# A change to a kernel

A Trainium2 kernel in raw Bass for eight cores. Each change is traced through the code before it is run; then its result is given, and at the end why.

## The inputs

From the reference program:

~~~python
kernel_name = 'mk_xattn_seq_d1_seqx_r8_f6de38'
~~~

The reference program's inputs, by name, type and shape, before any split over the cores:

~~~text
x: float32 [32, 56, 512]
ctx_4096: float32 [32, 1500, 512]
mask_BxS2_ik0: int32 [32, 1500]
L0_xattn_Wq: float32 [512, 512]
L0_xattn_bq: float32 [512]
L0_xattn_Wk: float32 [512, 512]
L0_xattn_bk: float32 [512]
L0_xattn_Wv: float32 [512, 512]
L0_xattn_bv: float32 [512]
L0_xattn_Wo: float32 [512, 512]
L0_xattn_bo: float32 [512]
L0_xattn_ln_g: float32 [512]
L0_xattn_ln_b: float32 [512]
~~~

## The kernel

This version passes the check below. Parts that the changes do not touch are left out, as marked.

~~~python
from contextlib import ExitStack
import concourse.bass as bass
from concourse import mybir
F32 = mybir.dt.float32
F32R = mybir.dt.float32r
I32 = mybir.dt.int32
ALU = mybir.AluOpType
ACT = mybir.ActivationFunctionType
AX = mybir.AxisListType
P = 128
B_ALL, L, S, D = 32, 56, 1500, 512
CORES = 8
B = B_ALL // CORES
NH, HD = 32, 16
KT = D // P
NG = 4
T = B * NG
SC = 125
NCH = S // SC
NP = 6
SP_ = S // NP
NQ = 3
SQ = S // NQ
NV = 3
NR = 3
DH = D // 2
NJ = 4
PW = 2 * L
HW = NJ * PW
NX = B * L
NT = 2
TR = NX // NT
SH = 4
NSH = NCH // SH
NPR = 6
KR = 96
EPS = 1e-5
MASKED = -3.0e38
FLOOR = -1.0e38
N_CONST = P + 4 + 3 * KT
def build_program(nc, ctxT, maskT, xT, x_rows, wqT, wkT, wvT, woT, constants, bo, ln_g, ln_b, out):
    with ExitStack() as ctx:
        def sb(name, shape, dt=F32):
            return ctx.enter_context(nc.sbuf_tensor(name + "_sb", shape, dt))
        def psum(name, shape):
            return ctx.enter_context(nc.psum_tensor(name, shape, F32))
        def sem(name):
            return ctx.enter_context(nc.semaphore(name))
        kk = sb("kk", [P, NJ, S], F32R)
        k_hi = sb("k_hi", [P, S], F32R)
        k_lo = sb("k_lo", [P, S], F32R)
        p_ring = sb("p_ring", [P, NPR, NCH, PW])
        v_sb = sb("v_sb", [P, NCH, D])
        q_nat = sb("q_nat", [P, 2, NG, B, L], F32R)
        q32 = sb("q32", [P, NG, NJ, L])
        qt = sb("qt", [P, 2, NJ, 2, L], F32R)
        p_sum = sb("p_sum", [P, 2, NJ, PW])
        m3 = sb("m3", [P, 2, 3], F32R)
        ident_r = sb("ident_r", [P, PW], F32R)
        o_rec = sb("o_rec", [P, L])
        o_odd = sb("o_odd", [P, L])
        att = sb("att", [P, NG, NX])
        ones = sb("ones", [P, 2, 32])
        const_sb = sb("const", [P, N_CONST])
        ident = const_sb[:, 0:P]
        head_mask = const_sb[:, P:P + 2]
        even_mask, odd_mask = const_sb[:, P + 2:P + 3], const_sb[:, P + 3:P + 4]
        bq_sb, bk_sb, bv_sb = (const_sb[:, at:at + KT] for at in range(P + 4, N_CONST, KT))
        eps = sb("eps", [P, 1])
        first_root = sb("first_root", [P, 1])
        stats = sb("stats", [P, NT, 6])
        mv = sb("mv", [P, NT, 2])
        std = sb("std", [P, NT])
        rstd = sb("rstd", [P, NT])
        nmean = sb("nmean", [P, 1])
        c_hi = sb("c_hi", [P, KT, S], F32R)
        c_lo = sb("c_lo", [P, KT, S], F32R)
        wk_hi = sb("wk_hi", [P, NG, KT, P], F32R)
        wk_lo = sb("wk_lo", [P, NG, KT, P], F32R)
        wv_hi = sb("wv_hi", [P, 2, KT, DH], F32R)
        wv_lo = sb("wv_lo", [P, 2, KT, DH], F32R)
        with ExitStack() as pieces:
            raw = pieces.enter_context(nc.sbuf_tensor("raw_sb", [P, NR, KT, SP_], F32))
# ... lines 84 to 86 left out
        stage = p_ring[:, :, :, :].rearrange("p r c n -> p (r c n)")
        x_raw = stage[:, 0:KT * NX].rearrange("p (k n) -> p k n", k=KT)
        at = KT * NX
        wq_raw = stage[:, at:at + KT * D].rearrange("p (k n) -> p k n", k=KT)
        at += KT * D
# ... lines 92 to 97 left out
        c_stage = v_flat[:, 6 * D:6 * D + NR * KT * SP_].rearrange("p (r k n) -> p r k n", r=NR, k=KT)
        q_raw = att
        q_flat = q_nat[:, :, :, :, :].rearrange("p s g b l -> p (s g b l)").bitcast(F32)
        wo_hi, wo_lo = (w[:, :, :, :].rearrange("p g k n -> p (g k n)").rearrange("p (g n) -> p g n", g=NG)
                        for w in (wk_hi, wk_lo))
        att_hi, att_lo = (w[:, 0].rearrange("p k n -> p (k n)")[:, 0:NG * NX].rearrange("p (g n) -> p g n", g=NG)
                          for w in (wv_hi, wv_lo))
        y = q_flat[:, 0:NT * D].rearrange("p (i n) -> p i n", i=NT)
# ... lines 106 to 108 left out
        ps_v = psum("ps_v", [P, 512])
        ps_rows = psum("ps_rows", [P, NQ, 512])
        ps_keys = [psum(f"ps_keys{i}", [P, 512]) for i in range(2)]
        ps_o = psum("ps_o", [P, 512])
        m_raw = ps_rows[:, 0, 504:506]
        q_banks = [ps_rows[:, 0], ps_rows[:, 1], ps_rows[:, 2], ps_keys[0]]
        out_banks = [ps_k, ps_v]
        wk_loaded = [sem(f"wk_loaded{i}") for i in range(2)]
# ... lines 117 to 147 left out
        q_lo_ready = sem("q_lo_ready")
        mask_ready = sem("mask_ready")
        qt_ready = sem("qt_ready")
        kproj_done = sem("kproj_done")
        k_hi_ready = sem("k_hi_ready")
        k_lo_ready = sem("k_lo_ready")
        vproj_done = sem("vproj_done")
        v_ready = sem("v_ready")
        rows_done = sem("rows_done")
        raw_max_ready = sem("raw_max_ready")
        max_hi_ready = sem("max_hi_ready")
        max_ready = sem("max_ready")
        max_turned = sem("max_turned")
        max_row_ready = sem("max_row_ready")
        keys_done = sem("keys_done")
        exp_done = sem("exp_done")
        sum_ready = sem("sum_ready")
        tree_step = sem("tree_step")
        tail_sum_ready = sem("tail_sum_ready")
        pv_done = sem("pv_done")
        rec_ready = sem("rec_ready")
        odd_ready = sem("odd_ready")
        even_ready = sem("even_ready")
        att_ready = sem("att_ready")
        wo_hi_ready = sem("wo_hi_ready")
        wo_lo_ready = sem("wo_lo_ready")
        att_hi_ready = sem("att_hi_ready")
        att_lo_ready = sem("att_lo_ready")
        xb_ready = sem("xb_ready")
        out_done = sem("out_done")
        y_ready = sem("y_ready")
        stats_ready = sem("stats_ready")
        mv_ready = sem("mv_ready")
        std_ready = sem("std_ready")
        rstd_ready = sem("rstd_ready")
        nmean_ready = sem("nmean_ready")
        yn_ready = sem("yn_ready")
        yg_ready = sem("yg_ready")
        y_first_ready = sem("y_first_ready")
        y_last_ready = sem("y_last_ready")
        LAST = T - 1
        LO_V = (0, 1, 3, 5)
        def piece(b, i):
            return c_stage[:, i - NR] if b == 0 and i >= NR else raw[:, i % NR]
        def piece_loaded(b, i):
            if b == 0:
                return (stage_loaded[i - NR], 16) if i >= NR else (raw_loaded[i], 16)
            return raw_loaded[i % NR], (2 * b + i // NR) * 16
        def low_split(b, i):
            if b == 0:
                if i in LO_V:
                    return c_lo_ready_v, LO_V.index(i) + 1
                return c_lo_ready, (2, 4).index(i) + 1
            return c_lo_ready, 2 + (b - 1) * NP + i + 1
        def parts(t):
            if t == 0:
                return ("k", 0), ("k", 1), ("v", 0), ("k", 2), ("v", 1), ("v", 2)
            return ("k", 0), ("k", 1), ("k", 2), ("v", 0), ("v", 1), ("v", 2)
        def part_bank(t, kind, i):
            return (ps_k, ps_v)[parts(t).index((kind, i)) % 2]
        def bank_taken(t, kind, i):
            n = parts(t).index((kind, i))
            if n < 2 and t == 0:
                return None
            u, (was, j) = (t, parts(t)[n - 2]) if n >= 2 else (t - 1, parts(t - 1)[n + 4])
            return (k_lo_ready, u * NQ + j + 1) if was == "k" else (v_ready, u * NV + j + 1)
        def last_sum(j, i):
            if (j, i) in ((2, 2), (3, 1)):
                return p_sum[0:SC, LAST % 2, j]
            return p_sum[0:SC, (LAST + 1) % 2, ((2, 0), (3, 0), (3, 2)).index((j, i))]
        def key_bank(n):
            return ps_keys[n % 2] if n < NJ * T * NSH - 1 else out_banks[0]
        block = ctx.enter_context(nc.Block())
        @block.sync
        def _(sp):
            def load_piece(b, i):
                if b:
                    before, j = (0, i) if b == 1 and i < NR else divmod(b * NP + i - NR, NP)
                    sp.wait_ge(c_hi_ready, before * NP + j + 1)
                    sp.wait_ge(*low_split(before, j))
                sp.dma_start(piece(b, i), ctxT[b, i]).then_inc(piece_loaded(b, i)[0], 16)
            def load_queries(b):
                sp.wait_ge(qt_ready, b * NG)
                for j in range(NJ):
                    for s, half in enumerate((0, 0, 1)):
                        sp.dma_start(q32[32 * s:32 * s + 32, :, j],
                                     q_nat[32 * j:32 * j + 32, half, :, b].bitcast(F32)).then_inc(q32_loaded, 16)
            def load_keys(t, j):
                sp.wait_ge(k_lo_ready, (t + 1) * NQ)
                if t:
                    sp.wait_ge(keys_done, ((t - 1) * NJ + j + 1) * NSH)
                rows = slice(32 * j, 32 * j + 32)
                sp.dma_start(kk[0:32, j].bitcast(F32), k_hi[rows].bitcast(F32)).then_inc(kk_loaded[j], 16)
                sp.dma_start(kk[32:64, j].bitcast(F32), k_lo[rows].bitcast(F32)).then_inc(kk_loaded[j], 16)
                sp.dma_start(kk[64:96, j].bitcast(F32), k_hi[rows].bitcast(F32)).then_inc(kk_loaded[j], 16)
                if t % NG == 0 and t:
                    mask_row(t // NG, j)
            def mask_row(b, j):
                sp.dma_start(kk[KR:KR + 1, j].bitcast(F32),
                             kk[100 + b:101 + b, 0].bitcast(F32)).then_inc(mask_row_loaded[j], 16)
# ... lines 248 to 272 left out
            for t in range(1, T):
                b, g = divmod(t, NG)
                if g == NG - 1 and b < B - 1:
                    load_queries(b + 1)
                    load_piece(b + 1, 3)
                    load_piece(b + 1, 4)
                load_keys(t, 0)
                load_keys(t, 1)
                if g == NG - 1 and b < B - 1:
                    load_piece(b + 1, 5)
                load_keys(t, 2)
                load_keys(t, 3)
                if g == 0 and b < B - 1:
                    sp.wait_ge(kk_loaded[NJ - 1], 48 * (t + 1))
                    for i in range(NR):
                        load_piece(b + 1, i)
                if t == (B - 1) * NG:
# ... lines 290 to 293 left out
                    sp.wait_ge(q32_loaded, (B - 1) * 12 * 16)
                    sp.dma_start(y[0:TR], x_rows.rearrange("(i p) n -> p i n", p=TR)).then_inc(x_in, 16)
                    sp.dma_start(g_out, ln_g.partition_broadcast(P)).then_inc(ln_loaded, 16)
            sp.wait_ge(qt_ready, T)
            sp.dma_start(b_out, ln_b.partition_broadcast(P)).then_inc(ln_loaded, 16)
            for i, ready in ((0, y_first_ready), (1, y_last_ready)):
                sp.wait_ge(ready, 1)
                sp.dma_start(out[i * TR:(i + 1) * TR], y[0:TR, i]).then_inc(out_stored, 16)
            sp.wait_ge(out_stored, 16 * NT)
        @block.tensor
        def _(pe):
            def project_q():
                pe.wait_ge(x_loaded, 16)
                pe.wait_ge(wq_loaded, 16)
                for g in range(NG):
                    for k in range(KT):
                        mm = nc.tensor.matmul(q_banks[g][:, 0:NX], wq_raw[:, k, g * P:(g + 1) * P],
                                              x_raw[:, k], start=(k == 0), stop=(k == KT - 1))
                    mm.then_inc(qproj_done, 1)
            def project_k(t, q, steps=range(KT)):
                b, g = divmod(t, NG)
# ... lines 315 to 330 left out
                if steps[-1] == KT - 1:
                    mm.then_inc(kproj_done, 1)
            def project_v(t, first, end):
                g = t % NG
                h = g // 2
                for step in range(first, end):
                    n, c, k = step // 8, step // 4 % 2, step % 4
                    if step % 8 == 0:
                        if t == 0 and n == 0:
                            pe.wait_ge(wv_lo_ready, 1)
                        if t == 2 and n == 0:
                            pe.wait_ge(wv_lo_last_ready, 1)
                        if bank_taken(t, "v", n):
                            pe.wait_ge(*bank_taken(t, "v", n))
                    at = ((g % 2) * 2 * NV + 2 * n + c) * SC
                    keys = slice(at, at + SC)
                    bank = part_bank(t, "v", n)[0:SC, c * DH:(c + 1) * DH]
                    hi, lo = c_hi[:, k, keys], c_lo[:, k, keys]
                    nc.tensor.matmul(bank, hi, wv_hi[:, h, k], start=(k == 0), stop=False)
                    nc.tensor.matmul(bank, hi, wv_lo[:, h, k], start=False, stop=False)
                    mm = nc.tensor.matmul(bank, lo, wv_hi[:, h, k], start=False, stop=(k == KT - 1))
                    if step % 8 == 7:
                        mm.then_inc(vproj_done, 1)
            def score_rows(u):
                t, j = divmod(u, NJ)
# ... lines 356 to 365 left out
                for c in range(NQ):
                    mm = nc.tensor.matmul(ps_rows[0:PW, c, 0:SQ], q, kk[0:KR + 1, j, c * SQ:(c + 1) * SQ],
                                          start=True, stop=True)
                mm.then_inc(rows_done, 1)
            def turn_max(u):
                pe.wait_ge(max_ready, u + 1)
                nc.tensor.matmul(ps_rows[0:3, 0, 0:PW], m3[0:PW, u % 2], ident_r[0:PW],
                                 start=True, stop=True).then_inc(max_turned, 1)
            def score_keys(u, i):
                t, j = divmod(u, NJ)
                n = u * NSH + i
                if i == 0:
                    pe.wait_ge(max_row_ready, u + 1)
                if n == NJ * T * NSH - 1:
                    pe.wait_ge(y_ready, 1)
                elif n >= 2:
                    pe.wait_ge(exp_done, n - 1)
                q = qt[0:KR + 3, t % 2, j].rearrange("p h l -> p (h l)")
                for c in range(SH):
                    at = (i * SH + c) * SC
                    mm = nc.tensor.matmul(key_bank(n)[0:SC, c * PW:(c + 1) * PW], kk[0:KR + 3, j, at:at + SC], q,
                                          start=True, stop=True)
                mm.then_inc(keys_done, 1)
            def times_v(t, i=None):
                g = t % NG
                if i is None:
                    pe.wait_ge(exp_done, (t + 1) * NJ * NSH)
                else:
                    pe.wait_ge(exp_done, ((t + 1) * NJ - 1) * NSH + i + 1)
                if i is None or i == 0:
                    if t:
                        pe.wait_ge(att_ready, t)
                    if g % 2 == 0:
                        pe.wait_ge(v_ready, (t + 2) * NV)
                    elif t == LAST:
                        pe.wait_ge(v_ready, T * NV)
                for c in range(NCH) if i is None else range(i * SH, (i + 1) * SH):
                    for j in range(NJ):
                        at = g * P + 32 * j
                        nc.tensor.matmul(
                            ps_o[32 * j:32 * j + 32, 0:PW], v_sb[0:SC, c, at:at + 32],
                            p_ring[0:SC, (t * NJ + j) % NPR, c],
                            start=(c == 0), stop=(c == NCH - 1), skip_group_check=True)
            def add_sums(j, sums, first=True, last=True):
                for h in range(2):
                    mm = nc.tensor.matmul(
                        ps_o[32 * j:32 * j + 32, PW:PW + L], ones[0:SC, h], sums[:, h * L:(h + 1) * L],
                        start=(first and h == 0), stop=(last and h == 1), skip_group_check=True)
                return mm
            def denominators(t):
                pe.wait_ge(sum_ready, (t + 1) * NJ)
                for j in range(NJ):
                    mm = add_sums(j, p_sum[0:SC, t % 2, j])
                mm.then_inc(pv_done, 1)
            def last_denominators_first():
                pe.wait_ge(tail_sum_ready, 4)
                pe.wait_ge(sum_ready, LAST * NJ + 1)
                add_sums(0, p_sum[0:SC, LAST % 2, 0])
                add_sums(1, p_sum[0:SC, LAST % 2, 1])
                add_sums(2, last_sum(2, 0), last=False)
                add_sums(3, last_sum(3, 0), last=False)
                add_sums(2, last_sum(2, 2), first=False)
            def last_denominators_rest():
                pe.wait_ge(sum_ready, LAST * NJ + 2)
                add_sums(3, last_sum(3, 1), first=False, last=False)
                pe.wait_ge(sum_ready, LAST * NJ + 3)
                add_sums(3, last_sum(3, 2), first=False).then_inc(pv_done, 1)
            def out_product(i, g):
                if i == 0 and g == 0:
                    pe.wait_ge(v_ready, T * NV - 1)
                if i == 1 and g == 0:
                    pe.wait_ge(v_ready, T * NV)
                bank, rows = out_banks[i][0:TR, :], slice(i * TR, (i + 1) * TR)
                if i == 1 and g == NG - 1:
                    pe.wait_ge(att_ready, T)
                    mm = nc.tensor.matmul(bank, att[:, g, rows], wo_out[:, g], start=False, stop=True)
                else:
                    if i == 0:
                        pe.wait_ge(wo_lo_ready, g + 1)
                    pe.wait_ge(att_lo_ready, 1 if i == 0 else g + 2)
                    nc.tensor.matmul(bank, att_hi[:, g, rows], wo_hi[:, g], start=(g == 0), stop=False)
                    nc.tensor.matmul(bank, att_hi[:, g, rows], wo_lo[:, g], start=False, stop=False)
                    mm = nc.tensor.matmul(bank, att_lo[:, g, rows], wo_hi[:, g], start=False, stop=(g == NG - 1))
                if g == NG - 1:
                    mm.then_inc(out_done, 1)
            def add_residual():
                pe.wait_ge(xb_ready, 1)
                nc.tensor.matmul(out_banks[1][0:TR, :], ident[0:TR, 0:TR], y[0:TR, 1], start=False, stop=False)
            def project_first_k(q):
                for i in (2 * q, 2 * q + 1):
# ... lines 456 to 459 left out
                bank = part_bank(0, "k", q)[:, 0:SQ]
                keys = slice(q * SQ, (q + 1) * SQ)
                for k in range(KT):
                    nc.tensor.matmul(bank, wk_hi[:, 0, k], c_hi[:, k, keys], start=(k == 0), stop=False)
                    nc.tensor.matmul(bank, wk_lo[:, 0, k], c_hi[:, k, keys], start=False, stop=False)
                for i in (2 * q, 2 * q + 1):
                    pe.wait_ge(*low_split(0, i))
                for k in range(KT):
                    mm = nc.tensor.matmul(bank, wk_hi[:, 0, k], c_lo[:, k, keys], start=False, stop=(k == KT - 1))
                mm.then_inc(kproj_done, 1)
            project_first_k(0)
            project_first_k(1)
# ... lines 472 to 613 left out
        def _(act):
            def split_hi(b, i):
                act.wait_ge(*piece_loaded(b, i))
                if b:
                    act.wait_ge(kproj_done, (b * NG - 1) * NQ + i // 2 + 1)
                    if i >= NV:
                        act.wait_ge(vproj_done, (b * NG - 1) * NV + i - NV + 1)
                nc.scalar.copy(c_hi[:, :, i * SP_:(i + 1) * SP_], piece(b, i)).then_inc(c_hi_ready, 1)
            def evict_k_hi(t, q):
                g = t % NG
                act.wait_ge(kproj_done, t * NQ + q + 1)
                if t and q == 0:
                    for j in range(NJ):
                        act.wait_ge(kk_loaded[j], 48 * t)
                nc.scalar.activation(k_hi[:, q * SQ:(q + 1) * SQ], part_bank(t, "k", q)[:, 0:SQ], ACT.Identity,
                                     bias=bk_sb[:, g:g + 1]).then_inc(k_hi_ready, 1)
            def evict_v(t, n):
                g = t % NG
                act.wait_ge(vproj_done, t * NV + n + 1)
                if t >= NG and g % 2 == 0 and n == 0:
                    act.wait_ge(pv_done, t - 2)
                if t == 0 and n == 1:
                    act.wait_ge(mask_loaded, 32)
                    for j in range(NJ):
                        act.wait_ge(mask_row_loaded[j], 16)
                if t == 1 and n == 0:
                    act.wait_ge(c_lo_ready, 2)
                    act.wait_ge(c_lo_ready_v, len(LO_V))
                c = (g % 2) * 2 * NV + 2 * n
                half = slice((g // 2) * DH, (g // 2 + 1) * DH)
                nc.scalar.copy(v_sb[0:SC, c:c + 2, half], part_bank(t, "v", n)[0:SC, :].rearrange(
                    "p (c n) -> p c n", c=2)).then_inc(v_ready, 1)
            def evict_max(u):
                t, j = divmod(u, NJ)
                act.wait_ge(max_turned, u + 1)
                nc.scalar.copy(qt[KR:KR + 3, t % 2, j], ps_rows[0:3, 0, 0:PW].rearrange(
                    "p (h l) -> p h l", h=2)).then_inc(max_row_ready, 1)
            def exps(u, parts_of_unit):
                if u >= NPR:
                    act.wait_ge(pv_done, (u - NPR) // NJ + 1)
                for i in parts_of_unit:
                    n = u * NSH + i
                    act.wait_ge(keys_done, n + 1)
                    nc.scalar.activation(p_ring[0:SC, u % NPR, i * SH:(i + 1) * SH],
                                         key_bank(n)[0:SC, 0:SH * PW].rearrange("p (c n) -> p c n", c=SH),
                                         ACT.Exp).then_inc(exp_done, 1)
            def split_wo_hi(g):
                if g == 0:
                    act.wait_ge(wo_loaded, 32)
                    act.wait_ge(kproj_done, T * NQ)
                nc.scalar.copy(wo_hi[:, g], wo_out[:, g]).then_inc(wo_hi_ready, 1)
            def split_att_hi(groups, rows, ready):
                act.wait_ge(att_ready, ready)
                nc.scalar.copy(att_hi[:, groups, rows], att[:, groups, rows]).then_inc(att_hi_ready, 1)
            AB, C = (0, 1), (2,)
            def split_wk_hi(i):
                groups = (slice(0, 1), slice(1, NG))[i]
                act.wait_ge(wk_loaded[i], 16)
                nc.scalar.copy(wk_hi[:, groups], wk_raw[:, groups]).then_inc(wk_hi_ready, 1)
            def split_wv_hi(h):
                act.wait_ge(wv_loaded[h], 16)
                nc.scalar.copy(wv_hi[:, h], wv_raw[:, h]).then_inc(wv_hi_ready, 1)
# ... lines 676 to 717 left out
            exps(3, AB)
            evict_v(1, 2)
            for t in range(2, LAST):
                b, g = divmod(t, NG)
                u = (t - 1) * NJ
                ahead = g == NG - 1 and b < B - 1
                evict_max(u)
                exps(u - 1, C)
# ... lines 726 to 742 left out
                exps(u + 2, AB)
                evict_v(t, 0)
                if ahead:
                    split_hi(b + 1, 3)
                evict_max(u + 3)
                exps(u + 2, C)
                exps(u + 3, AB)
                evict_v(t, 1)
                if ahead:
                    split_hi(b + 1, 4)
                evict_v(t, 2)
            u = (LAST - 1) * NJ
            evict_max(u)
# ... lines 756 to 763 left out
            evict_max(u + 2)
            exps(u + 1, C)
            exps(u + 2, AB)
            split_wo_hi(0)
            act.wait_ge(vproj_done, (T - 2) * NV)
            split_att_hi(slice(0, NG), slice(0, TR), 2 * NG)
            split_wo_hi(1)
            evict_max(u + 3)
            exps(u + 2, C)
            evict_v(LAST, 0)
            exps(u + 3, AB)
            split_wo_hi(2)
            split_wo_hi(3)
            for g in range(2):
                split_att_hi(g, slice(TR, NX), T - NG + g + 1)
            u = LAST * NJ
            evict_max(u)
            exps(u - 1, C)
            evict_v(LAST, 1)
            exps(u, AB)
            evict_max(u + 1)
            evict_v(LAST, 2)
            exps(u, C)
            exps(u + 1, AB)
            evict_max(u + 2)
            exps(u + 1, C)
            exps(u + 2, AB)
            split_att_hi(2, slice(TR, NX), T - 1)
            evict_max(u + 3)
            exps(u + 2, C)
            exps(u + 3, AB)
            exps(u + 3, C)
            act.wait_ge(consts_set, 1)
            nc.scalar.activation(first_root[:, :], eps[:, :], ACT.Sqrt)
            def root(i):
                act.wait_ge(mv_ready, i + 1)
                nc.scalar.activation(std[0:TR, i:i + 1], mv[0:TR, i, 1:2], ACT.Sqrt,
                                     bias=eps[0:TR, :]).then_inc(std_ready, 1)
            root(0)
            act.wait_ge(nmean_ready, 1)
            act.wait_ge(rstd_ready, 1)
            nc.scalar.activation(y[0:TR, 0], y[0:TR, 0], ACT.Identity, bias=nmean[0:TR, :],
                                 scale=rstd[0:TR, 0:1]).then_inc(yn_ready, 1)
            root(1)
        @block.vector
        def _(dve):
            def split_lo(i):
                dve.wait_ge(c_hi_ready, i + 1)
                keys = slice(i * SP_, (i + 1) * SP_)
                nc.vector.tensor_tensor(c_lo[:, :, keys], piece(0, i), c_hi[:, :, keys].bitcast(F32),
                                        ALU.subtract).then_inc(c_lo_ready_v, 1)
            def evict_k_lo(t, q):
                g = t % NG
                cols = slice(q * SQ, (q + 1) * SQ)
                dve.wait_ge(k_hi_ready, t * NQ + q + 1)
                nc.vector.scalar_tensor_tensor(
                    out=k_lo[:, cols], in0=part_bank(t, "k", q)[:, 0:SQ], scalar=bk_sb[:, g:g + 1],
                    in1=k_hi[:, cols].bitcast(F32), op0=ALU.add, op1=ALU.subtract).then_inc(k_lo_ready, 1)
            def row_max(u):
                m = m_raw[0:PW, u % 2:u % 2 + 1]
                hi = m3[0:PW, u % 2, 1:2]
                dve.wait_ge(rows_done, u + 1)
                nc.vector.tensor_reduce(m, ps_rows[0:PW, :, 0:SQ], AX.XY, ALU.max).then_inc(raw_max_ready, 1)
                dve.wait_ge(raw_max_ready, u + 1)
                nc.vector.tensor_scalar(hi, m, FLOOR, None, ALU.max).then_inc(max_hi_ready, 1)
                dve.wait_ge(max_hi_ready, u + 1)
                nc.vector.scalar_tensor_tensor(out=m3[0:PW, u % 2, 2:3], in0=m, scalar=FLOOR, in1=hi.bitcast(F32),
                                               op0=ALU.max, op1=ALU.subtract).then_inc(max_ready, 1)
            def chunk_sum(u):
                t, j = divmod(u, NJ)
                dve.wait_ge(exp_done, (u + 1) * NSH)
                if t >= 2 and j == 0:
                    dve.wait_ge(pv_done, t - 1)
                nc.vector.tensor_reduce(p_sum[0:SC, t % 2, j], p_ring[0:SC, u % NPR].rearrange("p c n -> p n c"),
                                        AX.X, ALU.add).then_inc(sum_ready, 1)
            def part_sum(j, i):
                u = LAST * NJ + j
                dve.wait_ge(exp_done, u * NSH + i + 1)
                if (j, i) == (3, 2):
                    dve.wait_ge(pv_done, LAST)
                nc.vector.tensor_reduce(last_sum(j, i), p_ring[0:SC, u % NPR, i * SH:(i + 1) * SH].rearrange("p c n -> p n c"),
                                        AX.X, ALU.add).then_inc(sum_ready, 1)
            def normalise(t):
                b, g = divmod(t, NG)
                dve.wait_ge(pv_done, t + 1)
                nc.vector.reciprocal(o_rec[:, :], ps_o[:, PW:PW + L]).then_inc(rec_ready, 1)
                dve.wait_ge(rec_ready, t + 1)
                nc.vector.scalar_tensor_tensor(
                    out=o_odd[:, :], in0=ps_o[:, L:PW], scalar=odd_mask, in1=o_rec[:, :],
                    op0=ALU.mult, op1=ALU.mult).then_inc(odd_ready, 1)
                nc.vector.scalar_tensor_tensor(
                    out=ps_o[:, 0:L], in0=ps_o[:, 0:L], scalar=even_mask, in1=o_rec[:, :],
                    op0=ALU.mult, op1=ALU.mult).then_inc(even_ready, 1)
                dve.wait_ge(odd_ready, t + 1)
                dve.wait_ge(even_ready, t + 1)
                nc.vector.scalar_tensor_tensor(
                    out=att[:, g, b * L:(b + 1) * L], in0=ps_o[:, 0:L], scalar=bv_sb[:, g:g + 1],
                    in1=o_odd[:, :], op0=ALU.add, op1=ALU.add).then_inc(att_ready, 1)
            def split_wk_lo(i):
                groups = (slice(0, 1), slice(1, NG))[i]
                dve.wait_ge(wk_hi_ready, i + 1)
                nc.vector.tensor_tensor(wk_lo[:, groups], wk_raw[:, groups], wk_hi[:, groups].bitcast(F32),
                                        ALU.subtract).then_inc(wk_lo_ready, 1)
            nc.vector.memset(ones[:, :, :], 0.0).then_inc(ones_cleared, 1)
            dve.wait_ge(ones_cleared, 1)
            for h in range(2):
                nc.vector.memset(ones[:, h, HD * h:HD * (h + 1)], 1.0)
            nc.vector.memset(eps[:, :], EPS)
            nc.vector.memset(m3[:, :, :].bitcast(F32), 1.0).then_inc(consts_set, 1)
            split_wk_lo(0)
            split_lo(0)
            split_lo(1)
            split_lo(3)
            dve.wait_ge(consts_loaded, 16)
            evict_k_lo(0, 0)
            dve.wait_ge(wv_hi_ready, 1)
            nc.vector.tensor_tensor(wv_lo[:, 0], wv_raw[:, 0], wv_hi[:, 0].bitcast(F32),
                                    ALU.subtract).then_inc(wv_lo_ready, 1)
            evict_k_lo(0, 1)
            split_lo(5)
            dve.wait_ge(mask_loaded, 16)
            nc.vector.tensor_scalar(mask_bias, mask_i, 0, MASKED, ALU.is_equal, ALU.mult).then_inc(mask_ready, 1)
            nc.vector.tensor_copy(ident_r[:, :], ident[:, 0:PW]).then_inc(ident_ready, 1)
            evict_k_lo(0, 2)
            split_wk_lo(1)
            for g in range(NG):
                dve.wait_ge(qproj_done, g + 1)
                nc.vector.tensor_scalar(q_raw[:, g], q_banks[g][:, 0:NX], bq_sb[:, g:g + 1], HD ** -0.5,
                                        ALU.add, ALU.mult).then_inc(q_raw_ready, 1)
            for g in range(NG):
                dve.wait_ge(q_hi_ready, g + 1)
# ... lines 895 to 941 left out
            def statistics(i, rows):
                nc.vector.bn_stats(stats[0:TR, i], rows).then_inc(stats_ready, 1)
                dve.wait_ge(stats_ready, i + 1)
                nc.vector.bn_aggr(mv[0:TR, i], stats[0:TR, i]).then_inc(mv_ready, 1)
            def root_inverse(i):
                dve.wait_ge(std_ready, i + 1)
                nc.vector.reciprocal(rstd[0:TR, i:i + 1], std[0:TR, i:i + 1]).then_inc(rstd_ready, 1)
            u = LAST * NJ
            row_max(u + 1)
# ... lines 951 to 955 left out
            dve.wait_ge(xb_ready, 1)
            nc.vector.tensor_tensor(y[0:TR, 0], out_banks[0][0:TR, :], y[0:TR, 0], ALU.add).then_inc(y_ready, 1)
            dve.wait_ge(y_ready, 1)
            statistics(0, y[0:TR, 0])
# ... lines 960 to 964 left out
            nc.vector.scalar_tensor_tensor(
                out=nmean[0:TR, :], in0=mv[0:TR, 0, 0:1], scalar=-1.0, in1=rstd[0:TR, 0:1],
                op0=ALU.mult, op1=ALU.mult).then_inc(nmean_ready, 1)
            normalise(LAST)
            dve.wait_ge(out_done, 2)
# ... lines 970 to 972 left out
            nc.vector.scalar_tensor_tensor(
                out=y[0:TR, 1], in0=out_banks[1][0:TR, :], scalar=mv[0:TR, 1, 0:1], in1=g_out[0:TR, :],
                op0=ALU.subtract, op1=ALU.mult).then_inc(yg_ready, 1)
            root_inverse(1)
            dve.wait_ge(rstd_ready, 2)
            dve.wait_ge(yg_ready, 1)
            nc.vector.scalar_tensor_tensor(
                out=y[0:TR, 1], in0=y[0:TR, 1], scalar=rstd[0:TR, 1:2], in1=b_out[0:TR, :],
                op0=ALU.mult, op1=ALU.add).then_inc(y_last_ready, 1)
        @block.gpsimd
        def _(pool):
            def split_lo(b, i):
                pool.wait_ge(c_hi_ready, b * NP + i + 1)
                keys = slice(i * SP_, (i + 1) * SP_)
                nc.gpsimd.tensor_tensor(c_lo[:, :, keys], piece(b, i), c_hi[:, :, keys].bitcast(F32),
                                        ALU.subtract).then_inc(c_lo_ready, 1)
            def query_blocks(t):
                b, g = divmod(t, NG)
                if b:
                    pool.wait_ge(q32_loaded, b * 12 * 16)
                else:
                    pool.wait_ge(q32_set_act, 6)
                    pool.wait_ge(q32_set_dve, 6)
                if t >= 2:
                    pool.wait_ge(keys_done, (t - 1) * NJ * NSH)
                nc.gpsimd.tensor_tensor(
                    qt[0:KR, t % 2], q32[0:KR, g].unsqueeze(2).to_broadcast([KR, NJ, 2, L]),
                    head_mask[0:KR].unsqueeze(1).unsqueeze(3).to_broadcast([KR, NJ, 2, L]),
                    ALU.mult).then_inc(qt_ready, 1)
            nc.gpsimd.memset(qt[KR:KR + 3, :, :, :, :].bitcast(F32), 1.0)
            nc.gpsimd.memset(kk[KR:KR + 3, :, :].bitcast(F32), -1.0).then_inc(rows_set, 1)
# ... lines 1004 to 1011 left out
            for t in range(1, T):
# ... lines 1013 to 1015 left out
                query_blocks(t)
                if g == NG - 1 and b < B - 1:
                    for i in range(NP - 1):
                        split_lo(b + 1, i)
            def split_wo_lo(g):
                pool.wait_ge(wo_hi_ready, g + 1)
                nc.gpsimd.tensor_tensor(wo_lo[:, g], wo_out[:, g], wo_hi[:, g].bitcast(F32),
                                        ALU.subtract).then_inc(wo_lo_ready, 1)
            def split_att_lo(groups, rows, ready):
                pool.wait_ge(att_hi_ready, ready)
                nc.gpsimd.tensor_tensor(att_lo[:, groups, rows], att[:, groups, rows],
                                        att_hi[:, groups, rows].bitcast(F32), ALU.subtract).then_inc(att_lo_ready, 1)
            split_wo_lo(0)
            split_att_lo(slice(0, NG), slice(0, TR), 1)
            for g in range(1, NG):
                split_wo_lo(g)
            for g in range(2):
                split_att_lo(g, slice(TR, NX), g + 2)
            pool.wait_ge(wo_loaded, 32)
            pool.wait_ge(x_in, 16)
            nc.gpsimd.tensor_tensor(y[0:TR], y[0:TR], bo_out[0:TR, :].unsqueeze(1).to_broadcast([TR, NT, D]),
                                    ALU.add).then_inc(xb_ready, 1)
            tree = v_sb[0:SC, 0:6, 0:PW]
            for j in range(2):
                u = LAST * NJ + j
                part = p_ring[0:SC, u % NPR]
                pool.wait_ge(exp_done, (u + 1) * NSH)
                if j == 0:
                    pool.wait_ge(pv_done, LAST - 1)
                else:
                    pool.wait_ge(tail_sum_ready, j)
                nc.gpsimd.tensor_tensor(tree, part[:, 0:6], part[:, 6:12], ALU.add).then_inc(tree_step, 1)
                pool.wait_ge(tree_step, 3 * j + 1)
                nc.gpsimd.tensor_tensor(tree[:, 0:3], tree[:, 0:3], tree[:, 3:6], ALU.add).then_inc(tree_step, 1)
                pool.wait_ge(tree_step, 3 * j + 2)
                nc.gpsimd.tensor_tensor(tree[:, 0], tree[:, 0], tree[:, 1], ALU.add).then_inc(tree_step, 1)
                pool.wait_ge(tree_step, 3 * j + 3)
                nc.gpsimd.tensor_tensor(p_sum[0:SC, LAST % 2, j], tree[:, 0], tree[:, 2],
                                        ALU.add).then_inc(tail_sum_ready, 1)
            split_att_lo(2, slice(TR, NX), 4)
            part = p_ring[0:SC, (LAST * NJ + 2) % NPR]
            pool.wait_ge(exp_done, (LAST * NJ + 2) * NSH + 2)
            pool.wait_ge(tail_sum_ready, 2)
            pool.wait_ge(pv_done, LAST)
            nc.gpsimd.tensor_tensor(tree[:, 0:4], part[:, 0:4], part[:, 4:8], ALU.add).then_inc(tree_step, 1)
            pool.wait_ge(tree_step, 7)
            nc.gpsimd.tensor_tensor(tree[:, 0:2], tree[:, 0:2], tree[:, 2:4], ALU.add).then_inc(tree_step, 1)
            pool.wait_ge(tree_step, 8)
            nc.gpsimd.tensor_tensor(last_sum(2, 0), tree[:, 0], tree[:, 1], ALU.add).then_inc(tail_sum_ready, 1)
            part = p_ring[0:SC, (LAST * NJ + 3) % NPR]
            pool.wait_ge(exp_done, (LAST * NJ + 3) * NSH + 1)
            pool.wait_ge(tail_sum_ready, 3)
            nc.gpsimd.tensor_tensor(tree[:, 0:2], part[:, 0:2], part[:, 2:4], ALU.add).then_inc(tree_step, 1)
            pool.wait_ge(tree_step, 9)
            nc.gpsimd.tensor_tensor(last_sum(3, 0), tree[:, 0], tree[:, 1], ALU.add).then_inc(tail_sum_ready, 1)
            pool.wait_ge(ln_loaded, 32)
            pool.wait_ge(yn_ready, 1)
            nc.gpsimd.tensor_tensor(y[0:TR, 0], y[0:TR, 0], g_out[0:TR, :], ALU.mult).then_inc(yn_ready, 1)
            pool.wait_ge(yn_ready, 2)
            nc.gpsimd.tensor_tensor(y[0:TR, 0], y[0:TR, 0], b_out[0:TR, :], ALU.add).then_inc(y_first_ready, 1)
def kernel(x, ctx_4096, mask_BxS2_ik0, L0_xattn_Wq, L0_xattn_bq, L0_xattn_Wk, L0_xattn_bk,
           L0_xattn_Wv, L0_xattn_bv, L0_xattn_Wo, L0_xattn_bo, L0_xattn_ln_g, L0_xattn_ln_b):
    import numpy as np
    import concourse.bacc as bacc
    from concourse.bass_utils import run_bass_kernel_spmd
    def c(a):
        return np.ascontiguousarray(a)
    def weight(w):
        return c(np.asarray(w).T.reshape(KT, P, D).transpose(1, 0, 2).reshape(P, KT * D))
    def column(v):
        return c(np.asarray(v).reshape(KT, P).T)
    x = np.asarray(x)
    context = np.asarray(ctx_4096)
    mask = np.asarray(mask_BxS2_ik0)
    rows = np.arange(P)
    head_mask = ((rows[:, None] // HD) % 2 == np.arange(2)[None, :]).astype(np.float32)
    shared = {
        "wqT": weight(L0_xattn_Wq), "woT": weight(L0_xattn_Wo),
# ... lines 1094 to 1100 left out
    for core in range(CORES):
        mine = slice(core * B, (core + 1) * B)
        in_maps.append({
            "ctxT": c(context[mine].reshape(B, NP, SP_, KT, P).transpose(0, 1, 4, 3, 2)),
            "maskT": c(mask[mine]),
            "xT": c(x[mine].reshape(NX, KT, P).transpose(2, 1, 0)),
            "x_rows": c(x[mine].reshape(NX, D)), **shared})
    nc = bacc.Bacc("TRN2", target_bir_lowering=False, num_devices=1)
    ap = {n: nc.dram_tensor(n, a.shape, mybir.dt.from_np(a.dtype), kind="ExternalInput").ap()
          for n, a in in_maps[0].items()}
    out = nc.dram_tensor("out", (NX, D), F32, kind="ExternalOutput").ap()
    build_program(nc, ap["ctxT"], ap["maskT"], ap["xT"], ap["x_rows"], ap["wqT"], ap["wkT"],
                  ap["wvT"], ap["woT"], ap["constants"], ap["bo"], ap["ln_g"], ap["ln_b"], out)
    r = run_bass_kernel_spmd(nc, in_maps, core_ids=list(range(CORES)))
    return np.concatenate([r.results[core]["out"].reshape(B, L, D) for core in range(CORES)])
~~~

## The check

Each version is built for the chip and then run in the instruction-level simulator with its race detector on. The run must end, and the outputs must be finite and agree with the reference within bounds. A version can fail by a data race, a semaphore race, a deadlock, NaN or inf, wrong values, a read of memory that it has not written, or a refusal by the build. The simulator fills memory that was never written with NaN and refuses most reads of bytes that still belong to an earlier tile.

## Change 1, to the kernel above

~~~diff
--- before.py
+++ after.py
@@ -58,6 +58,7 @@
         m3 = sb("m3", [P, 2, 3], F32R)
         ident_r = sb("ident_r", [P, PW], F32R)
         o_rec = sb("o_rec", [P, L])
+        o_both = sb("o_both", [P, L])
         o_odd = sb("o_odd", [P, L])
         att = sb("att", [P, NG, NX])
         ones = sb("ones", [P, 2, 32])
@@ -166,8 +167,10 @@
         tail_sum_ready = sem("tail_sum_ready")
         pv_done = sem("pv_done")
         rec_ready = sem("rec_ready")
+        products_done = sem("products_done")
+        both_ready = sem("both_ready")
+        biased_ready = sem("biased_ready")
         odd_ready = sem("odd_ready")
-        even_ready = sem("even_ready")
         att_ready = sem("att_ready")
         wo_hi_ready = sem("wo_hi_ready")
         wo_lo_ready = sem("wo_lo_ready")
@@ -215,6 +218,8 @@
             if (j, i) in ((2, 2), (3, 1)):
                 return p_sum[0:SC, LAST % 2, j]
             return p_sum[0:SC, (LAST + 1) % 2, ((2, 0), (3, 0), (3, 2)).index((j, i))]
+        def sums_at(t):
+            return ps_rows[:, 1, 0:L] if t == LAST else ps_o[:, PW:PW + L]
         def key_bank(n):
             return ps_keys[n % 2] if n < NJ * T * NSH - 1 else out_banks[0]
         block = ctx.enter_context(nc.Block())
@@ -402,20 +407,22 @@
                 for c in range(NCH) if i is None else range(i * SH, (i + 1) * SH):
                     for j in range(NJ):
                         at = g * P + 32 * j
-                        nc.tensor.matmul(
+                        mm = nc.tensor.matmul(
                             ps_o[32 * j:32 * j + 32, 0:PW], v_sb[0:SC, c, at:at + 32],
                             p_ring[0:SC, (t * NJ + j) % NPR, c],
                             start=(c == 0), stop=(c == NCH - 1), skip_group_check=True)
-            def add_sums(j, sums, first=True, last=True):
+                if t == LAST and i == NSH - 1:
+                    mm.then_inc(products_done, 1)
+            def add_sums(j, sums, first=True, last=True, t=LAST):
                 for h in range(2):
                     mm = nc.tensor.matmul(
-                        ps_o[32 * j:32 * j + 32, PW:PW + L], ones[0:SC, h], sums[:, h * L:(h + 1) * L],
+                        sums_at(t)[32 * j:32 * j + 32], ones[0:SC, h], sums[:, h * L:(h + 1) * L],
                         start=(first and h == 0), stop=(last and h == 1), skip_group_check=True)
                 return mm
             def denominators(t):
                 pe.wait_ge(sum_ready, (t + 1) * NJ)
                 for j in range(NJ):
-                    mm = add_sums(j, p_sum[0:SC, t % 2, j])
+                    mm = add_sums(j, p_sum[0:SC, t % 2, j], t=t)
                 mm.then_inc(pv_done, 1)
             def last_denominators_first():
                 pe.wait_ge(tail_sum_ready, 4)
@@ -782,9 +789,9 @@
             evict_v(LAST, 1)
             exps(u, AB)
             evict_max(u + 1)
-            evict_v(LAST, 2)
             exps(u, C)
             exps(u + 1, AB)
+            evict_v(LAST, 2)
             evict_max(u + 2)
             exps(u + 1, C)
             exps(u + 2, AB)
@@ -845,20 +852,26 @@
                                         AX.X, ALU.add).then_inc(sum_ready, 1)
             def normalise(t):
                 b, g = divmod(t, NG)
-                dve.wait_ge(pv_done, t + 1)
-                nc.vector.reciprocal(o_rec[:, :], ps_o[:, PW:PW + L]).then_inc(rec_ready, 1)
+                if t == LAST:
+                    dve.wait_ge(products_done, 1)
+                else:
+                    dve.wait_ge(pv_done, t + 1)
+                nc.vector.tensor_scalar(o_odd[:, :], ps_o[:, L:PW], odd_mask, None, ALU.mult).then_inc(odd_ready, 1)
+                dve.wait_ge(odd_ready, t + 1)
+                nc.vector.scalar_tensor_tensor(
+                    out=o_both[:, :], in0=ps_o[:, 0:L], scalar=even_mask, in1=o_odd[:, :],
+                    op0=ALU.mult, op1=ALU.add).then_inc(both_ready, 1)
+                dve.wait_ge(both_ready, t + 1)
+                if t == LAST:
+                    dve.wait_ge(pv_done, T)
+                nc.vector.reciprocal(o_rec[:, :], sums_at(t)).then_inc(rec_ready, 1)
+                nc.vector.scalar_tensor_tensor(
+                    out=o_odd[:, :], in0=sums_at(t), scalar=bv_sb[:, g:g + 1], in1=o_both[:, :],
+                    op0=ALU.mult, op1=ALU.add).then_inc(biased_ready, 1)
+                dve.wait_ge(biased_ready, t + 1)
                 dve.wait_ge(rec_ready, t + 1)
-                nc.vector.scalar_tensor_tensor(
-                    out=o_odd[:, :], in0=ps_o[:, L:PW], scalar=odd_mask, in1=o_rec[:, :],
-                    op0=ALU.mult, op1=ALU.mult).then_inc(odd_ready, 1)
-                nc.vector.scalar_tensor_tensor(
-                    out=ps_o[:, 0:L], in0=ps_o[:, 0:L], scalar=even_mask, in1=o_rec[:, :],
-                    op0=ALU.mult, op1=ALU.mult).then_inc(even_ready, 1)
-                dve.wait_ge(odd_ready, t + 1)
-                dve.wait_ge(even_ready, t + 1)
-                nc.vector.scalar_tensor_tensor(
-                    out=att[:, g, b * L:(b + 1) * L], in0=ps_o[:, 0:L], scalar=bv_sb[:, g:g + 1],
-                    in1=o_odd[:, :], op0=ALU.add, op1=ALU.add).then_inc(att_ready, 1)
+                nc.vector.tensor_tensor(att[:, g, b * L:(b + 1) * L], o_odd[:, :], o_rec[:, :],
+                                        ALU.mult).then_inc(att_ready, 1)
             def split_wk_lo(i):
                 groups = (slice(0, 1), slice(1, NG))[i]
                 dve.wait_ge(wk_hi_ready, i + 1)
@@ -1052,7 +1065,6 @@
                 pool.wait_ge(tree_step, 3 * j + 3)
                 nc.gpsimd.tensor_tensor(p_sum[0:SC, LAST % 2, j], tree[:, 0], tree[:, 2],
                                         ALU.add).then_inc(tail_sum_ready, 1)
-            split_att_lo(2, slice(TR, NX), 4)
             part = p_ring[0:SC, (LAST * NJ + 2) % NPR]
             pool.wait_ge(exp_done, (LAST * NJ + 2) * NSH + 2)
             pool.wait_ge(tail_sum_ready, 2)
@@ -1068,6 +1080,7 @@
             nc.gpsimd.tensor_tensor(tree[:, 0:2], part[:, 0:2], part[:, 2:4], ALU.add).then_inc(tree_step, 1)
             pool.wait_ge(tree_step, 9)
             nc.gpsimd.tensor_tensor(last_sum(3, 0), tree[:, 0], tree[:, 1], ALU.add).then_inc(tail_sum_ready, 1)
+            split_att_lo(2, slice(TR, NX), 4)
             pool.wait_ge(ln_loaded, 32)
             pool.wait_ge(yn_ready, 1)
             nc.gpsimd.tensor_tensor(y[0:TR, 0], y[0:TR, 0], g_out[0:TR, :], ALU.mult).then_inc(yn_ready, 1)
~~~

### Trace

1. The diff, hunk by hunk.
 - `o_both` is a new SBUF tensor, [P, 56] F32, 224 bytes per partition.
 - `products_done`, `both_ready` and `biased_ready` are added and `even_ready` is removed.
 - `sums_at(t)` selects `ps_rows[:, 1, 0:L]` for LAST = 15, else `ps_o[:, PW:PW + L]`.
 - `times_v` keeps `mm` and increments `products_done` at t = 15, i = 2.
 - `add_sums` writes `sums_at(t)`, with t defaulting to LAST; `denominators` passes its t.
 - ACT: `evict_v(LAST, 2)` moves after `exps(u, C)` and `exps(u + 1, AB)`.
 - `normalise` is rewritten over `o_odd`, `o_both`, `o_rec`, `att`.
 - Pool: `split_att_lo(2, ...)` moves after the fourth `tail_sum_ready`.

2. Does `o_both` fit? Printed SBUF tensors, in bytes: kk 24000, k_hi and k_lo 12000, p_ring 32256, v_sb 24576, q_nat 7168, q32, qt, p_sum and att 14336, c_hi and c_lo 48000, the four weight tensors 32768, raw 12000, m3 24, ident_r 448, o_rec and o_odd 448, ones 256, const 576, small ones 92. The sum is 208948, and with `o_both` 209172. The Trainium skill's SBUF page gives about 208 KiB usable, so about 3,600 bytes remain before alignment. About thirty tensors rounded to 32 bytes cost under 1 KiB. Lines 84 to 86 are left out and may allocate, so the total is not complete, but 224 bytes is small growth. Two more semaphores net stay within the 256 on the core, of which some are reserved, on the names printed.

3. Is each new operand legal? `tensor_scalar(o_odd, ps_o[:, L:PW], odd_mask, None, mult)` has one PSUM tensor and a [P,1] scalar. The `o_both` instruction has in0 in PSUM and in1 in SBUF. The reciprocal reads PSUM. The biased instruction reads `sums_at(t)` in PSUM and `o_both` in SBUF. The last product reads two SBUF tensors, both starting at partition 0. No Vector instruction takes two PSUM tensors, and the old in-place PSUM write is gone. All [128, 56] shapes agree.

4. Are the values the same? With a = even·ps_o[0:L] + odd·ps_o[L:PW] and sum s, the result is (s·bv + a)·(1/s) = a/s + bv. The old result was even·x/s + bv + odd·y/s. These differ by rounding only.

5. Do the Vector instructions order their own reads and writes? For t = 0: odd goes to 1 and is waited on before `o_both` reads `o_odd`; both goes to 1 and is waited on before the biased write into `o_odd`, so the only earlier reader has finished. `biased_ready` and `rec_ready` are waited on before `att`. For t = 1 the first write to `o_odd` could meet t = 0's final read. `pv_done` 2 follows `times_v(1)`, which has `pe.wait_ge(att_ready, t)` with t = 1, so that read is complete. The same chain covers `o_rec`. `o_both`'s old reader is covered by the `biased_ready` wait. For t = 15, `products_done` replaces `pv_done`, and `times_v(15, 0)` waits `att_ready` 15. Every increment is one per call, so t + 1 is the right threshold.

6. Can PE overwrite `ps_o` under the reads? `times_v(t + 1)` needs `att_ready` t + 1. Before `att` issues, the odd, both, biased and reciprocal reads have all been waited for. No writer of `ps_o` remains after t = 15 in the printed helpers, because `add_sums` for LAST now targets another bank.

7. Is PSUM bank 1 of `ps_rows` free when the LAST sums arrive? Its users are `q_banks[1]` early and `score_rows`, read by `row_max`. `last_denominators_first` waits `tail_sum_ready` 4. The fourth increment follows `exp_done` (15·4+3)·3+1 = 190, so `keys_done` 190, so `max_row_ready` 64, then `max_turned` 64, then `max_ready` 64. That comes after the reduce of unit 63, since `row_max` waits `raw_max_ready` inside. No reader is left. `evict_max` touches bank 0 only.

8. Do the accumulation bits hold? `add_sums(2, ..., last=False)`, `add_sums(3, ..., last=False)`, then the continuing pieces interleave two groups in one bank. They sit on partitions 64–95 and 96–127. The PSUM page says the clear reaches the written quadrants only, so neither disturbs the other. Each quadrant's first h = 0 matmul has start set, which discards the old row scores' bits.

9. Is `products_done` reached, and by the right instruction? It needs i = 2 at t = 15. The calls lie in lines 472 to 613, left out. The i branch, with its threshold ((t+1)·NJ−1)·NSH+i+1, and `elif t == LAST` serve split calls; the calls themselves are unseen. `mm` is the last matmul of c = 11, j = 3, and matmuls complete in program order, so value 1 means all products landed. `normalise(LAST)` then waits `pv_done` 16 before touching `sums_at(15)`.

10. Can the later `evict_v(LAST, 2)` close a cycle? Its increment is `v_ready` 48, awaited by `times_v(15, 0)` and `out_product(1, 0)`. The former also needs `exp_done` 190, which ACT issues after the eviction, so it adds nothing. The latter would hang only if PE places it ahead of the keys of unit 60 chunk 2 or unit 61 chunks 0 and 1, which ACT now needs first. PE's order is left out. The eviction's own wait, `vproj_done` 48, likewise meets no new printed condition. This remains open but narrow.

11. Can the later `split_att_lo(2)` close one? `att_lo_ready` 4 is awaited by `out_product(1, 2)`. Pool now first needs `pv_done` 15 and `exp_done` 190, hence the first key chunk of unit 63 on PE. A hang needs `out_product(1, 2)` ahead of that chunk in the hidden order. `last_denominators_first` needs only the tail sums, now earlier. `split_att_lo(2)` touches `att`, `att_hi`, `att_lo`, not `tree` or `p_sum`, so the move adds no memory conflict. `yn_ready` waits come afterwards on Pool, while `yn_ready`'s first step on ACT does not need `att_lo_ready` 4 by the printed lines: y row 0 depends on `out_product(0, ...)`.

12. Weighing: no printed line shows a fault. The riskiest new access is the sums into `ps_rows` bank 1, closed by `pe.wait_ge(tail_sum_ready, 4)` through `max_ready` 64; the early `ps_o` read is closed by `dve.wait_ge(products_done, 1)`. What is left is a possible hang from the two moved instructions against the unseen PE order. The forecast is a pass.

Verdict before the run: it passes the check (chance of passing: 80 in 100).

### Result

The version passed the check. It also gave the right result on a Trainium2 chip.

## Why change 1 passed

A near version failed with a data race:

~~~text
PsumBankConflict: PSUM bank conflict (core 0): DVE READ(ps_o) and the earlier PE WRITE(ps_o) both use PSUM bank 7, partitions 96-127, and nothing orders them: the earlier instruction is PE instruction #3688 and engine DVE is only synchronized with PE instructions through #3684.
Prior Instruction I-4959 :  PE Matmult out=[dt.float32@ps_o_set+49264:[[512, 32], [1, 56]]] in=[dt.float32@p_sum_sb_set+280:[[896, 125], [1, 56]], dt.float32@ones_sb_set+32:[[64, 125], [1, 32]]] start_tensor_calc=False stop_tensor_calc=True tile_size=(128, 32) tile_position=(0, 96)  update:S[pv_done]++1
[cut]
~~~

From that version to this one:

~~~diff
--- before.py
+++ after.py
@@ -219,4 +219,6 @@
                 return p_sum[0:SC, LAST % 2, j]
             return p_sum[0:SC, (LAST + 1) % 2, ((2, 0), (3, 0), (3, 2)).index((j, i))]
+        def sums_at(t):
+            return ps_rows[:, 1, 0:L] if t == LAST else ps_o[:, PW:PW + L]
         def key_bank(n):
             return ps_keys[n % 2] if n < NJ * T * NSH - 1 else out_banks[0]
@@ -412,8 +414,8 @@
                 if t == LAST and i == NSH - 1:
                     mm.then_inc(products_done, 1)
-            def add_sums(j, sums, first=True, last=True):
+            def add_sums(j, sums, first=True, last=True, t=LAST):
                 for h in range(2):
                     mm = nc.tensor.matmul(
-                        ps_o[32 * j:32 * j + 32, PW:PW + L], ones[0:SC, h], sums[:, h * L:(h + 1) * L],
+                        sums_at(t)[32 * j:32 * j + 32], ones[0:SC, h], sums[:, h * L:(h + 1) * L],
                         start=(first and h == 0), stop=(last and h == 1), skip_group_check=True)
                 return mm
@@ -421,5 +423,5 @@
                 pe.wait_ge(sum_ready, (t + 1) * NJ)
                 for j in range(NJ):
-                    mm = add_sums(j, p_sum[0:SC, t % 2, j])
+                    mm = add_sums(j, p_sum[0:SC, t % 2, j], t=t)
                 mm.then_inc(pv_done, 1)
             def last_denominators_first():
@@ -863,7 +865,7 @@
                 if t == LAST:
                     dve.wait_ge(pv_done, T)
-                nc.vector.reciprocal(o_rec[:, :], ps_o[:, PW:PW + L]).then_inc(rec_ready, 1)
+                nc.vector.reciprocal(o_rec[:, :], sums_at(t)).then_inc(rec_ready, 1)
                 nc.vector.scalar_tensor_tensor(
-                    out=o_odd[:, :], in0=ps_o[:, PW:PW + L], scalar=bv_sb[:, g:g + 1], in1=o_both[:, :],
+                    out=o_odd[:, :], in0=sums_at(t), scalar=bv_sb[:, g:g + 1], in1=o_both[:, :],
                     op0=ALU.mult, op1=ALU.add).then_inc(biased_ready, 1)
                 dve.wait_ge(biased_ready, t + 1)
~~~

At t = LAST, `normalise` now starts reading `ps_o` after `dve.wait_ge(products_done, 1)`, before `pv_done` reaches T. That is safe only if PE writes nothing more to that bank without being ordered behind these reads. The line that keeps it right is `return ps_rows[:, 1, 0:L] if t == LAST else ps_o[:, PW:PW + L]`, used as the output in `add_sums` and as the source of the reciprocal and the biased product.

In the near version `add_sums` still wrote `ps_o[32 * j:32 * j + 32, PW:PW + L]`. The message shows such a matmul, the one that carries `update:S[pv_done]++1`, in bank 7, partitions 96-127. A DVE read of `ps_o` is synchronized only through PE #3684, before that write, #3688. The columns differ, but the PSUM page's collision rule counts bank and quadrant, not address. The reader is likely the `o_odd` or `o_both` instruction; the message does not name it.

The bank chosen instead, bank 1 of `ps_rows`, is free: `pe.wait_ge(tail_sum_ready, 4)` implies `exp_done` 190, `max_row_ready` 64 and hence the end of the last `row_max` reduce. Reads of the sums wait for `dve.wait_ge(pv_done, T)`.

The trace in hindsight. The forecast was right. Steps 6 and 7 decided it: no `ps_o` writer is left at LAST, and the new bank has no reader left. Step 6 did not name the bank and quadrant rule that makes the near version's disjoint columns collide.

False step: step 10 names only `times_v(15, 0)` and `out_product(1, 0)` as waiting for `v_ready` 48. `times_v(14)` waits for it too, through `pe.wait_ge(v_ready, (t + 2) * NV)` with g = 2, and its `exp_done` 180 comes before the eviction. So it also had to stand after the keys of unit 60 chunk 2 and unit 61 chunks 0 and 1 in PE's unseen order.

Step 11 is also wrong that `last_denominators_first` "needs only the tail sums": it waits for `sum_ready` 61 as well, a count that DVE makes.

Steps 2, 9, 10 and 11 rested on left-out lines. The pass settles their doubts for the simulator: the build fits, `products_done` is reached, and the two moved instructions close no cycle. The run on the chip gave the right result as well.

To carry over. When a change lets an engine read a PSUM tile before the last PE write of its group, check that every later PE write, disjoint columns included, goes to another bank or quadrant or is ordered behind that read, and that, where another bank is taken, its last reader is done before PE writes there.
